# A change to a kernel

A Trainium2 kernel in raw Bass. Each change is traced through the code before it is run; then its result is given, and at the end why.

## The inputs

From the reference program:

~~~python
kernel_name = 'mk_cond_seq_d4_seqx_r8_7ae296'
~~~

The reference program's inputs, by name, type and shape:

~~~text
x: float32 [32, 128, 144]
cond_1152: float32 [32, 144]
L0_cond_g1: float32 [1]
L0_cond_g2: float32 [1]
L0_cond_qkv_w: float32 [432, 144]
L0_cond_qkv_b: float32 [432]
L0_cond_qg: float32 [1]
L0_cond_kg: float32 [1]
L0_cond_proj_w: float32 [144, 144]
L0_cond_proj_b: float32 [144]
L0_cond_fc1_w: float32 [576, 144]
L0_cond_fc1_b: float32 [576]
L0_cond_fc2_w: float32 [144, 576]
L0_cond_fc2_b: float32 [144]
L0_cond_ada_w: float32 [864, 144]
L0_cond_ada_b: float32 [864]
L1_cond_w_qkv: float32 [144, 432]
L1_cond_b_qkv: float32 [432]
L1_cond_w_proj: float32 [144, 144]
L1_cond_b_proj: float32 [144]
L1_cond_w_fc1: float32 [144, 576]
L1_cond_b_fc1: float32 [576]
L1_cond_w_fc2: float32 [576, 144]
L1_cond_b_fc2: float32 [144]
L1_cond_w_ada: float32 [144, 864]
L1_cond_b_ada: float32 [864]
L2_cond_qkv_w: float32 [144, 432]
L2_cond_qkv_b: float32 [432]
L2_cond_out_w: float32 [144, 144]
L2_cond_out_b: float32 [144]
L2_cond_w1: float32 [144, 576]
L2_cond_b1: float32 [576]
L2_cond_w2: float32 [576, 144]
L2_cond_b2: float32 [144]
L2_cond_ada_w: float32 [144, 864]
L2_cond_ada_b: float32 [864]
L3_cond_qkv_w: float32 [144, 432]
L3_cond_qkv_b: float32 [432]
L3_cond_proj_w: float32 [144, 144]
L3_cond_proj_b: float32 [144]
L3_cond_fc1_w: float32 [144, 576]
L3_cond_fc1_b: float32 [576]
L3_cond_fc2_w: float32 [576, 144]
L3_cond_fc2_b: float32 [144]
L3_cond_ada_w: float32 [144, 864]
L3_cond_ada_b: float32 [864]
~~~

## The kernel

This version passes the check below. Parts that the changes do not touch are left out, as marked.

~~~python
from contextlib import ExitStack
import concourse.bass as bass
from concourse import mybir
F32 = mybir.dt.float32
BF16 = mybir.dt.bfloat16
ALU = mybir.AluOpType
ACT = mybir.ActivationFunctionType
AX_X = mybir.AxisListType.X
LAYERS = 4
FLOW = "aaat"
KINDS = "a" * LAYERS
SEQS, TOK, DIM = 32, 128, 144
HEADS = 16
# ... lines 14 to 19 left out
GB = 4
GT = GB * TOK
GROUPS = SEQS // GB
NG = LAYERS * GROUPS
QKM = 96
QKT = 2 * DIM // QKM
# ... lines 26 to 39 left out
CHUNKS = HEADS // CH
STEPS = GB * CHUNKS
# ... lines 42 to 44 left out
def layer_of(g):
    return g // GROUPS
def flow_of(g):
    return FLOW[layer_of(g)]
# ... lines 49 to 62 left out
def uses_of(g):
    J, L = g + 1, g + 2
    early = J < NG and flow_of(J) == "t"
# ... lines 66 to 85 left out
CONSTS = 4 + 1 + QKM // HEADS + 2 + 1 + 1
MASKS = 6 + 4 + 3
PER_GROUP = {
# ... lines 89 to 94 left out
    "qk_done": QKT, "qk_taken": QKT, "qk_high": QKT, "qk_mid": QKT, "qk_low": QKT,
    "v_done": 2, "v_ready": 2,
    "score_done": STEPS, "max_done": STEPS, "max_high": GB, "max_low": GB,
    "mT_done": GB, "mT_copied": GB,
    "st_done": STEPS, "exp_done": STEPS, "pv_done": STEPS,
# ... lines 100 to 104 left out
    "qk_rest": QKT, "qk_sq": QKT, "norm_done": 1, "norm_max": 1, "norm_ln": 1, "norm_exp": 1, "norm_y2": 1, "norm_t": 1,
    "norm_y": 1, "spread_done": QKT, "qk_scaled": QKT,
# ... lines 107 to 125 left out
def blocks_kernel(nc, t, out):
    ctx = ExitStack()
    with ctx:
# ... lines 129 to 158 left out
        part_high = sb("part_high", [QKM, QKT, GT], BF16)
        part_mid = sb("part_mid", [QKM, QKT, GT], BF16)
        part_low = sb("part_low", [QKM, QKT, GT], BF16)
        qk_rest = sb("qk_rest", [QKM, QKT, GT])
# ... lines 163 to 184 left out
        pick = sb("pick", [QKM, QKT, 2 * HEADS])
        spread = sb("spread", [2 * HEADS, 2 * DIM])
        head_gain = sb("head_gain", [2 * HEADS, 1])
        norm_room = sb("norm_room", [128, 2 * HALF_STACK])
        n0 = QKT * GT
        qk_raw = norm_room[0:QKM, 0:n0].rearrange("p (t n) -> p t n", t=QKT)
        norm2 = norm_room[0:2 * HEADS, n0:n0 + GT]
        norm_y = norm_room[0:2 * HEADS, n0 + GT:n0 + 3 * GT].rearrange("p (i n) -> p i n", i=2)
# ... lines 193 to 221 left out
        score_bank = [ps(f"score_bank{i}") for i in range(2)]
        st_bank = [ps(f"st_bank{i}") for i in range(2)]
        o_bank = [ps(f"o_bank{i}") for i in range(2)]
        lin = [ps(f"lin{i}") for i in range(2)]
        mod_banks = (lin, score_bank, st_bank, o_bank)
# ... lines 227 to 235 left out
        def need(eng, name, g, k):
            unit, n = (1, PER_GROUP[name]) if name in PER_GROUP else (16, PER_GROUP_DMA[name])
            if name in TOKEN_ONLY:
                g = g - FIRST_TOKEN_GROUP
            value = unit * (n * g + k + 1)
            if value > 0:
                eng.wait_ge(S[name], value)
# ... lines 243 to 251 left out
        def half_of(g, b, c):
            return c // 2 if flow_of(g) == "a" else b // 2
        def score_columns(s, g, b, c, j, rows):
            at = half_of(g, b, c) * HALF
            room = stack[g % 2][s][at:at + rows, :]
            if flow_of(g) == "a":
# ... lines 258 to 260 left out
        def _(eng):
# ... lines 262 to 279 left out
            def load_gates(g):
                at = first_seq(g)
                for w in range(2):
                    src = gates_dram[layer_of(g), w, at:at + GB].rearrange("b n -> (b n)")
                    eng.dma_start(gates[:, w, :, :].rearrange("p b n -> p (b n)"), src.partition_broadcast(128))\
                       .then_inc(S["gates_loaded"], 16)
            def store_parts(L):
                for i, (part, ready) in enumerate(((part_high, "qk_high"), (part_mid, "qk_mid"),
                                                   (part_low, "qk_low"))):
                    need(eng, ready, L, QKT - 1)
                    if i == 0:
                        need(eng, "stack_loaded", L - 1, STACK_LOADS - 1)
                    for s, T, p0, p1 in ((0, 0, 0, QKM), (0, 1, 0, DIM - QKM), (1, 1, DIM - QKM, QKM), (1, 2, 0, QKM)):
# ... lines 293 to 295 left out
                        r = at[0] * DIM + T * QKM + p0 - s * DIM
# ... lines 297 to 305 left out
            def load_stack(L):
                need(eng, "parts_stored", L, LAST_STORE)
                if flow_of(L) == "a":
                    need(eng, "st_done", L - 2, STEPS - 1)
# ... lines 310 to 329 left out
                    n = i % 2 * TOK
                    eng.dma_start(v_dram[i // 2, :, n:n + TOK, :].rearrange("h t d -> t h d"),
                                  v_tok[:, i, :].rearrange("p (h d) -> p h d", d=HD)).then_inc(S["v_stored"], 16)
                need(eng, "v_stored", J, GB - 1)
                need(eng, "v_mixed", J - 1, 1)
                eng.dma_start(v_mix[:, :, :].rearrange("p (f b) n -> p f (b n)", f=2),
                              v_dram.rearrange("f h t d -> f (h t d)").rearrange("f (r c) -> r f c", r=128))\
                   .then_inc(S["v_loaded"], 16)
            def load_max(g, b):
                need(eng, "mT_copied", g, b)
                if b == 0:
                    need(eng, "stack_loaded", g, STACK_LOADS - 1)
                for f in range(2):
                    at = b // 2 * HALF + f * HEADS
                    row = f * HALF + MAX_ROW
                    eng.dma_start(stack[g % 2][0][row:row + 2, :].rearrange("r (h n) -> r h n", n=GT)
                                  [:, :, b * TOK:(b + 1) * TOK], max_T[at:at + HEADS, b, :]).then_inc(S[f"m_loaded{b}"], 16)
            load_gates(0)
            eng.wait_ge(setup["pads"], 32)
            eng.wait_ge(setup["mods_done"], LAYERS)
            store_parts(0)
            load_stack(0)
            def body(g):
                J, L = g + 1, g + 2
                if g >= 0 and flow_of(g) == "a":
                    load_max(g, 2)
# ... lines 356 to 361 stand in the diff
                    store_parts(L)
# ... lines 363 to 369 stand in the diff
                    return
                need(eng, "x_mlp", g, 1)
                if layer_of(g) == LAYERS - 1:
                    at = first_seq(g)
                    eng.dma_start(out[at:at + GB].rearrange("b t d -> t b d"), x[:, at:at + GB, :])\
                       .then_inc(setup["out"], 16)
                if J < NG:
                    load_gates(J)
            for g in range(-1, NG):
                body(g)
            eng.wait_ge(setup["out"], 16 * GROUPS)
        @block.gpsimd
        def _(eng):
            eng.memset(ident[:, :], 0.0).then_inc(setup["const"], 1)
            eng.memset(pick[:, :, :], 0.0).then_inc(setup["const"], 1)
            eng.memset(spread[:, :], 0.0).then_inc(setup["const"], 1)
            eng.memset(neg_half[:, :], -0.5).then_inc(setup["const"], 1)
            eng.wait_ge(setup["const"], 4)
            eng.affine_select(out=ident[:, :], in_=ident[:, :], compare_op=ALU.not_equal, fill=1.0,
                              base=0, pattern=[[-1, 128]], channel_multiplier=1).then_inc(setup["const"], 1)
            heads = pick[:, :, :].rearrange("p t (s h) -> p t s h", s=2)
            for a in range(QKM // HEADS):
                eng.affine_select(out=heads, in_=heads, compare_op=ALU.not_equal, fill=1.0, base=-a * HEADS,
                                  pattern=[[0, QKT], [0, 2], [-1, HEADS]], channel_multiplier=1)\
                   .then_inc(setup["const"], 1)
                eng.wait_ge(setup["const"], 6 + a)
            eng.affine_select(out=heads[:, :, 0, :], in_=heads[:, :, 0, :], compare_op=ALU.is_ge, fill=0.0,
                              base=DIM - 1, pattern=[[-QKM, QKT], [0, HEADS]], channel_multiplier=-1)\
               .then_inc(setup["const"], 1)
            eng.affine_select(out=heads[:, :, 1, :], in_=heads[:, :, 1, :], compare_op=ALU.is_ge, fill=0.0,
                              base=-DIM, pattern=[[QKM, QKT], [0, HEADS]], channel_multiplier=1)\
               .then_inc(setup["const"], 1)
            rows = spread[:, :].rearrange("m (s d h) -> m s d h", s=2, d=HD)
# ... lines 403 to 411 left out
            for i, first in enumerate((0, HEADS // 2, HALF, HALF + HEADS // 2)):
                eng.affine_select(out=minus, in_=minus, compare_op=ALU.not_equal, fill=-1.0, base=-first,
# ... lines 414 to 424 left out
            def mods_of(g, i):
# ... lines 426 to 429 left out
                eng.tensor_copy(mods[i][:, :, :], mod_main[:, layer_of(g), 2 * i:2 * i + 2, at:at + GB])\
                   .then_inc(S[name], 1)
                eng.tensor_copy(mods_rem[i][:, :, :], mod_rem[:, layer_of(g), 2 * i:2 * i + 2, at:at + GB])\
                   .then_inc(S[name], 1)
            def rstd_of(g, i, h=0):
                piece = Piece(i, h)
                need(eng, ("n1_var", "n2_var")[i], g, piece.var + 2)
                need(eng, ("n1_ready", "n2_ready")[i], g - 1, piece.normed)
                eng.tensor_tensor(rstd[i][:, piece.here], var[i][:, piece.here], neg_half[:, piece.here], ALU.pow)\
                   .then_inc(S[("n1_rstd", "n2_rstd")[i]], 1)
# ... lines 440 to 442 left out
            def lows(L):
                for T in range(QKT):
                    need(eng, "qk_mid", L, T)
                    if T == 0:
                        need(eng, "parts_stored", L - 1, LAST_STORE)
                    eng.tensor_tensor(part_low[:, T, :], qk_rest[:, T, :], part_mid[:, T, :], ALU.subtract)\
                       .then_inc(S["qk_low"], 1)
            def reorder(J):
                need(eng, "stack_loaded", J, STACK_LOADS - 1)
                need(eng, "st_done", J - 2, STEPS - 1)
                for s in range(2):
                    eng.tensor_copy(stack[J % 2][s].rearrange("p (c m) -> p c m", m=TOK),
                                    stage[s].rearrange("p (m c) -> p c m", m=TOK)).then_inc(S["reordered"], 1)
            eng.wait_ge(setup["mods_kept"], 2 * LAYERS + 1)
            mods_of(0, 0)
            rstd_of(0, 0)
            rstd_of(1, 0)
            lows(0)
            def body(g):
                J, L, M = g + 1, g + 2, g + 3
                if L < NG:
                    mods_of(L, 0)
                if g >= 0:
                    mods_of(g, 1)
                if J < NG and flow_of(J) == "t":
                    reorder(J)
                if L < NG and layer_of(L):
                    lows(L)
                if M < NG:
# ... lines 472 to 482 stand in the diff
        @block.scalar
        def _(eng):
            eng.wait_ge(setup["c"], 32)
            eng.activation(c_exp[:, 0, :], cT[:, :], ACT.Exp, scale=-1.0).then_inc(setup["c_exp"], 1)
            eng.activation(c_exp_rem[:, 0, :], cT_rem[0:REM, :], ACT.Exp, scale=-1.0)\
               .then_inc(setup["c_exp"], 1)
            for h in range(4):
                n = SEQS // 4
                eng.dma_start(x[:, h * n:(h + 1) * n, :], t["x"][h * n:(h + 1) * n].rearrange("b t d -> t b d"))\
                   .then_inc(setup["x"], 16)
            eng.dma_start(part_of[:, :], t["part_of"]).then_inc(setup["part_of"], 16)
            eng.wait_ge(setup["stage_clear"], 1 + LAYERS)
            for l in range(LAYERS):
                for r in (0, MID_ROW):
                    src = t[f"h_w{l}"][128:DIM, :].rearrange("(o r) n -> o r n", o=1).broadcast_to([3, REM, W_COLS])
                    eng.dma_start(w_stage[l][r:r + 3 * REM, :], src).then_inc(setup[f"staged{l}"], 16)
                eng.dma_start(w_stage[l][BIAS_ROW:BIAS_ROW + 3, :], t[f"h_w{l}"][DIM, :].partition_broadcast(3))\
                   .then_inc(setup[f"staged{l}"], 16)
                done = setup["weights" if l else "weights_first"]
                eng.dma_start(w_h[l][:, :], t[f"h_w{l}"][0:128, :]).then_inc(done, 16)
                eng.dma_start(w_o[l][:, :], t[f"o_w{l}"][0:128, :]).then_inc(done, 16)
                eng.dma_start(w_o_rem[l][O_ROW:O_ROW + REM + 1, :], t[f"o_w{l}"][128:DIM + 1, :]).then_inc(done, 16)
                eng.dma_start(w_f2[l][:, 0:4, :], t[f"f2_w{l}"][0:512, :].rearrange("(t p) n -> p t n", p=128))\
                   .then_inc(done, 16)
                eng.dma_start(w_f2[l][0:65, 4, :], t[f"f2_w{l}"][512:HIDDEN + 1, :]).then_inc(done, 16)
# ... lines 508 to 515 left out
            def modulated(g, i, h=0):
# ... lines 517 to 525 left out
                flow = "a" if i else flow_of(g)
# ... lines 527 to 538 left out
            def squares(L, T):
                need(eng, "qk_taken", L, T)
                if T == 0:
                    need(eng, "qk_low", L - 1, QKT - 1)
                eng.activation(qk_sq[:, T, :], qk_raw[:, T, :], ACT.Square).then_inc(S["qk_sq"], 1)
            def head_norms(L):
                need(eng, "norm_max", L, 0)
                eng.activation(norm_t[:, 0, :], norm2, ACT.Ln).then_inc(S["norm_ln"], 1)
                need(eng, "norm_ln", L, 0)
                eng.activation(norm_y[:, 0, :], norm_t[:, 0, :], ACT.Exp, scale=-0.5)\
                   .then_inc(S["norm_exp"], 1)
            def high(L, T):
                if T == 0:
                    need(eng, "parts_stored", L - 1, LAST_STORE)
                if layer_of(L) == 0:
                    need(eng, "qk_scaled", L, T)
                    src = qk_raw[:, T, :]
                else:
                    need(eng, "qk_done", L, T)
                    src = score_bank[T % 2][0:QKM, :]
                eng.activation(part_high[:, T, :], src, ACT.Copy).then_inc(S["qk_high"], 1)
            def values(J, h):
                need(eng, "v_done", J, h)
                bank = lin[LIN_BANK[f"V{h}"]][:, 0:2 * DIM]
                if flow_of(J) == "t":
# ... lines 564 to 567 left out
                if h == 0:
                    need(eng, "pv_done", J - 1, STEPS - 1)
# ... lines 570 to 572 left out
            def mixed_values(J):
                need(eng, "v_loaded", J, 0)
                need(eng, "pv_done", J - 1, STEPS - 1)
# ... lines 576 to 579 left out
            def copy_max(g, b):
                need(eng, "mT_done", g, b)
                if g and flow_of(g - 1) == "a":
# ... lines 583 to 608 left out
            for T in range(QKT):
                squares(0, T)
            head_norms(0)
            for T in range(QKT):
                high(0, T)
            def attention(g):
                L = g + 2
                more, normed_heads = L < NG, L < NG and layer_of(L) == 0
                for i in range(STEPS):
                    if g >= 0:
# ... lines 619 to 621 left out
                        else:
                            need(eng, "pv_done", g - 1, i - PBUFS + STEPS)
                        eng.activation(probs[:, i % PBUFS, :], st_bank[i % 2][:, :], ACT.Exp, scale=float(HD) ** -0.5)\
                           .then_inc(S["exp_done"], 1)
# ... lines 626 to 629 left out
                    if i in (3, 4) and g + 1 < NG and flow_of(g + 1) == "t":
                        values(g + 1, i - 3)
                    if i == 5 and g >= 0:
                        copy_max(g, 3)
                    if i in (8, 9, 12) and more:
                        T = (8, 9, 12).index(i)
                        if normed_heads:
                            squares(L, T)
                        else:
                            high(L, T)
                    if i >= 6 and i % 4 == 2 and g >= 0:
                        copy_o(g, (i - 6) // 4)
                    if i >= 10 and i % 4 == 2 and g >= 0:
                        copy_oT(g, (i - 10) // 4)
                if normed_heads:
                    head_norms(L)
                elif g >= 0:
                    first_use("gelu_table", g, GELU[layer_of(g)])
                if g >= 0:
                    copy_o(g, 3)
            def body(g):
                J, L = g + 1, g + 2
                normed_heads = L < NG and layer_of(L) == 0
                late = J < NG and flow_of(J) == "a"
                attention(g)
                if normed_heads and g >= 0:
                    first_use("gelu_table", g, GELU[layer_of(g)])
                if g >= 0:
# ... lines 658 to 672 stand in the diff
                    mixed_values(J)
                for h in range(2 if g >= 0 else 0):
                    half = slice(h * GT // 2, (h + 1) * GT // 2)
                    need(eng, "fc2_done", g - 1, h)
                    for T in range(FCT):
                        need(eng, "fc1_done", g, h * FCT + T)
                        m = FCM[T]
                        eng.activation(gelu[0:m, T, half], lin[LIN_BANK[f"F{h}{T}"]][0:m, 0:GT // 2],
# ... lines 681 to 686 stand in the diff
                    copy_max(J, 0)
                    copy_max(J, 1)
            for g in range(-1, NG):
                body(g)
        @block.vector
        def _(eng):
            eng.memset(stage_room[:, :], 0.0).then_inc(setup["stage_clear"], 1)
            for l in range(LAYERS):
                eng.memset(w_o_rem[l][:, :], 0.0).then_inc(setup["stage_clear"], 1)
            eng.memset(oT_rem[0:O_ROW, :], 0.0).then_inc(setup["ones"], 1)
            for buf in (h1T_rem[0], h1T_rem[1], h2T_rem, oT_rem[O_ROW:128]):
                eng.memset(buf[:, :], 1.0).then_inc(setup["ones"], 1)
            eng.memset(gelu[64:128, FCT - 1, :], 1.0).then_inc(setup["ones"], 1)
            eng.memset(table_use[:, :], 0.0).then_inc(setup["ones"], 1)
            eng.memset(v_aug[:, :, :, :], 1.0).then_inc(setup["ones"], 1)
            eng.wait_ge(setup["c_exp"], 2)
            eng.tensor_scalar(c_exp[:, 1, :], c_exp[:, 0, :], 1.0, None, ALU.add).then_inc(setup["silu"], 1)
            eng.tensor_scalar(c_exp_rem[:, 1, :], c_exp_rem[:, 0, :], 1.0, None, ALU.add).then_inc(setup["silu"], 1)
            eng.memset(silu_rem[:, :], 1.0).then_inc(setup["silu"], 1)
            eng.wait_ge(setup["silu"], 3)
            eng.reciprocal(c_exp[:, 0, :], c_exp[:, 1, :]).then_inc(setup["silu"], 1)
            eng.reciprocal(c_exp_rem[:, 0, :], c_exp_rem[:, 1, :]).then_inc(setup["silu"], 1)
            eng.wait_ge(setup["silu"], 5)
            eng.tensor_tensor(silu[:, :], cT[:, :], c_exp[:, 0, :], ALU.mult).then_inc(setup["silu"], 1)
            eng.tensor_tensor(silu_rem[0:REM, :], cT_rem[0:REM, :], c_exp_rem[:, 0, :], ALU.mult)\
# ... lines 712 to 714 left out
            eng.tensor_scalar(gain[:, :], gain[:, :], float(DIM) ** 0.5, None, ALU.mult).then_inc(setup["picks"], 1)
            eng.tensor_scalar(spread[:, :], spread[:, :], head_gain[:, 0:1], float(HD) ** 0.5, ALU.mult, ALU.mult)\
# ... lines 717 to 721 left out
            def statistics(g, i, h=0):
# ... lines 723 to 735 left out
                if layer_of(g) == 0:
                    eng.tensor_tensor(mean_sq[:, 0, at], moments[i][:, at, 0], moments[i][:, at, 0], ALU.mult)\
# ... lines 738 to 742 left out
                    eng.tensor_scalar(var[i][:, at], mean_sq[:, 1, at], float(DIM), 1e-24, ALU.mult, ALU.max)\
# ... lines 744 to 747 left out
            def normalise(g, i, h=0):
# ... lines 749 to 751 left out
                for b in piece.seqs:
                    if layer_of(g) == 0:
                        ins = eng.tensor_scalar(normed[i][:, b, :], rows_of(g, b), rstd[i][:, b:b + 1], None, ALU.mult)
                    else:
                        ins = eng.tensor_scalar(normed[i][:, b, :], rows_of(g, b), moments[i][:, b, 0:1], rstd[i][:, b:b + 1],
                                                ALU.subtract, ALU.mult)
# ... lines 758 to 763 left out
            def modulated(L):
# ... lines 765 to 769 left out
                for b in range(2, 4):
                    c = (b - 2) * 256
                    eng.tensor_scalar(columns_of(hT_last[0], flow_of(L), b), bank[0:REM_ROWS, c + TOK:c + 2 * TOK]
                                      .rearrange("p (t e) -> p t e", e=BLOCKS),
                                      mods_rem[0][:, 1, b:b + 1], mods_rem[0][:, 0, b:b + 1], ALU.mult, ALU.add)\
                       .then_inc(S["h1_ready_dve"], 1)
                for b in range(2, 4):
                    c = (b - 2) * 256
                    eng.tensor_scalar(columns_of(h1T[L % 2], flow_of(L), b), bank[:, c:c + TOK]
                                      .rearrange("p (t e) -> p t e", e=BLOCKS),
                                      mods[0][:, 1, b:b + 1], mods[0][:, 0, b:b + 1], ALU.mult, ALU.add)\
# ... lines 781 to 808 left out
                                  rem[LOW_ROW:REM_ROWS, tok], ALU.subtract).then_inc(S[done], 1)
            def raw(L, T):
                need(eng, "qk_done", L, T)
                if T == 0:
                    need(eng, "qk_high", L - 1, QKT - 1)
                    need(eng, "qk_rest", L - 1, QKT - 1)
                eng.tensor_copy(qk_raw[:, T, :], score_bank[T % 2][0:QKM, :]).then_inc(S["qk_taken"], 1)
            def head_norms(L):
                need(eng, "norm_done", L, 0)
                need(eng, "norm_y", L - 1, 0)
                eng.tensor_scalar(norm2, score_bank[1][0:2 * HEADS, :], 1e-24, None, ALU.max)\
                   .then_inc(S["norm_max"], 1)
            def newton(L):
                need(eng, "norm_exp", L, 0)
                eng.tensor_tensor(norm_t[:, 1, :], norm_y[:, 0, :], norm_y[:, 0, :], ALU.mult)\
                   .then_inc(S["norm_y2"], 1)
                need(eng, "norm_y2", L, 0)
                eng.scalar_tensor_tensor(out=norm_t[:, 0, :], in0=norm_t[:, 1, :], scalar=-0.5,
                                         in1=norm2, op0=ALU.mult, op1=ALU.mult)\
                   .then_inc(S["norm_t"], 1)
                need(eng, "norm_t", L, 0)
                need(eng, "spread_done", L - 1, QKT - 1)
                eng.scalar_tensor_tensor(out=norm_y[:, 1, :], in0=norm_t[:, 0, :], scalar=1.5,
                                         in1=norm_y[:, 0, :], op0=ALU.add, op1=ALU.mult)\
                   .then_inc(S["norm_y"], 1)
            def fit(L):
# ... lines 835 to 841 stand in the diff
                if T == 0:
                    need(eng, "qk_low", L - 1, QKT - 1)
                if layer_of(L) == 0:
                    eng.tensor_tensor(qk_rest[:, T, :], qk_raw[:, T, :], part_high[:, T, :], ALU.subtract)\
                       .then_inc(S["qk_rest"], 1)
                else:
                    eng.tensor_tensor(qk_rest[:, T, :], score_bank[T % 2][0:QKM, :],
                                      part_high[:, T, :], ALU.subtract).then_inc(S["qk_taken"], 1)
                need(eng, "qk_taken" if layer_of(L) else "qk_rest", L, T)
                if T == 0:
                    need(eng, "parts_stored", L - 1, LAST_STORE)
                eng.tensor_copy(part_mid[:, T, :], qk_rest[:, T, :]).then_inc(S["qk_mid"], 1)
            def mid_or_raw(L, T):
                if layer_of(L) == 0:
                    raw(L, T)
                else:
                    mid(L, T)
            def maximum(g, i):
                b, c = divmod(i, CHUNKS)
                need(eng, "score_done", g, i)
                if c == 0:
                    need(eng, "max_low", g - 1, b)
                eng.tensor_reduce(maxima[:, b, CH * c:CH * c + CH],
                                  score_bank[i % 2][:, :].rearrange("p (h k) -> p h k", h=CH), AX_X, ALU.max)\
                   .then_inc(S["max_done"], 1)
            def split_max(g, b):
# ... lines 868 to 875 left out
            def divide(g, b):
# ... lines 877 to 884 left out
                eng.tensor_tensor(o_tok[:, b % 2, :].rearrange("p (h d) -> p h d", d=HD), o[:, :, 0:HD],
                                  o_recip[:, b % 2, :].rearrange("p (h r) -> p h r", r=1)
                                  .broadcast_to([128, HEADS, HD]), ALU.mult).then_inc(S["o_normed"], 1)
            def residual(g, h, which):
# ... lines 889 to 899 left out
                eng.tensor_tensor(gated[:, h, :], lin[LIN_BANK[f"{use}{h}"]][:, 0:2 * DIM],
                                  gates[:, which, 2 * h:2 * h + 2, :].rearrange("p b n -> p (b n)"), ALU.mult)\
# ... lines 902 to 909 left out
            for l in range(LAYERS):
# ... lines 911 to 916 left out
                eng.tensor_scalar(w_h_rem[l][:, :], w_parts[:, 0, :], part_of[:, 0:1], None, ALU.mult)\
# ... lines 918 to 922 left out
                eng.scalar_tensor_tensor(out=w_h_rem[l][:, :], in0=w_parts[:, 1, :], scalar=part_of[:, 1:2],
                                         in1=w_h_rem[l][:, :], op0=ALU.mult, op1=ALU.add)\
                   .then_inc(setup["split"], 1)
                eng.wait_ge(setup["split"], 7 * l + 6)
                eng.scalar_tensor_tensor(out=w_h_rem[l][:, :], in0=w_rest, scalar=part_of[:, 2:3],
                                         in1=w_h_rem[l][:, :], op0=ALU.mult, op1=ALU.add)\
                   .then_inc(setup["split"], 1)
                eng.wait_ge(setup["mods_done"], l + 1)
                for main, n, bank in ((mod_main, 128, mod_banks[l][0][:, 0:128]),
# ... lines 932 to 937 left out
                    else:
                        eng.tensor_scalar(d[:, 0, 1, :], v[:, 0, 1, :], 1.0, gain[0:n, 0:1], ALU.add, ALU.mult)
                        ins = eng.tensor_scalar(d[:, 1, 1, :], v[:, 1, 1, :], 1.0, gain[0:n, 1:2], ALU.add, ALU.mult)
# ... lines 941 to 950 left out
            for T in range(QKT):
# ... lines 952 to 954 left out
            fit(0)
            for T in range(QKT):
                mid(0, T)
            def body(g):
                J, L, M = g + 1, g + 2, g + 3
                normed_heads = L < NG and layer_of(L) == 0
                if g >= 0:
                    for i in range(AHEAD, STEPS):
# ... lines 963 to 967 left out
                if L < NG:
                    last_parts(L, 0)
                if g >= 0:
                    divide(g, 0)
                if L < NG:
                    mid_or_raw(L, 0)
                    mid_or_raw(L, 1)
                if g >= 0:
                    divide(g, 1)
                if L < NG:
                    mid_or_raw(L, 2)
                if M < NG:
                    statistics(M, 0)
                if normed_heads:
                    head_norms(L)
                if g >= 0:
                    divide(g, 2)
                if M < NG and not normed_heads:
                    normalise(M, 0)
                if normed_heads:
                    newton(L)
                if g >= 0:
                    residual(g, 0, 0)
                    divide(g, 3)
                    statistics(g, 1, 0)
# ... lines 993 to 998 stand in the diff
                if g >= 0:
                    residual(g, 1, 0)
                    last_parts(g, 1, 0)
                    statistics(g, 1, 1)
                if J < NG:
                    maximum(J, 0)
                if g >= 0:
                    normalise(g, 1, 1)
                if J < NG:
# ... lines 1008 to 1019 stand in the diff
                body(g)
        @block.tensor
        def _(eng):
            def bank_of(use, g):
                before = USE_BEFORE[use, g]
                if before is not None:
                    _, name, k = LIN_USES[before[0]]
                    need(eng, name, before[1], k)
                return lin[LIN_BANK[use]]
            eng.wait_ge(setup["silu"], 7)
            for l in range(LAYERS):
                eng.wait_ge(setup[f"ada{l}"], 32)
                shifts, rows = mod_banks[l]
                for j, k in enumerate((0, 1, 3, 4)):
                    for m, c0, c1 in ((128, 0, k * DIM), (REM, 128, k * DIM + 128)):
                        o = shifts[0:m, c0 + j * SEQS:c0 + (j + 1) * SEQS]
                        eng.matmul(o, w_ada[l][:, c1:c1 + m], silu[:, :], start=True, stop=False)
                        eng.matmul(o, w_ada_rem[l][:, c1:c1 + m], silu_rem[:, :], start=False, stop=True)
                for w in range(2):
                    o = rows[0:SEQS, w * DIM:(w + 1) * DIM]
                    c1 = (2 + 3 * w) * DIM
                    eng.matmul(o, silu[:, :], w_ada[l][:, c1:c1 + DIM], start=True, stop=False)
                    ins = eng.matmul(o, silu_rem[:, :], w_ada_rem[l][:, c1:c1 + DIM], start=False, stop=True)
                ins.then_inc(setup["mods_done"], 1)
            eng.wait_ge(setup["mods_kept"], 2 * LAYERS)
            eng.matmul(lin[0][0:REM_ROWS, :], copier[:, :], mod_last[:, :, :, :].rearrange("p l i b -> p (l i b)"),
                       start=True, stop=True).then_inc(setup["mods_done"], 1)
            def flip_rows(g, i, h):
                use = ("T1_", "T2_")[i] + str(h)
                need(eng, ("n1_ready", "n2_ready")[i], g, Piece(i, 0 if i == 0 else h).ready)
                bank = bank_of(use, g)
                for b in (0, 1):
                    src = normed[i][:, 2 * h + b, :]
                    eng.transpose(bank[:, b * 256:b * 256 + TOK], src[:, 0:128], ident[:, :])
                    ins = eng.transpose(bank[0:REM_ROWS, b * 256 + TOK:(b + 1) * 256],
                                        normed_last[i][:, 2 * h + b, :], ident[:, :])
                ins.then_inc(S[("t1_done", "t2_done")[i]], 1)
            def queries_keys(L, T, long=True, short=True):
                bank = score_bank[T % 2][0:QKM, :]
                l = layer_of(L)
                cols = slice(W_QK + T * QKM, W_QK + (T + 1) * QKM)
                if long:
                    if T == 0:
                        need(eng, "h1_ready_act", L, 3)
                        need(eng, "h1_ready_dve", L, 3)
# ... lines 1065 to 1071 stand in the diff
                if short:
                    if T == 0:
                        need(eng, "h1_parts", L, 3)
                    eng.matmul(bank, w_h_rem[l][:, cols], h1T_rem[L % 2][:, :], start=False, stop=True)\
                       .then_inc(S["qk_done"], 1)
            def head_norms(L):
                need(eng, "qk_taken", L, 1)
                for T in range(QKT):
                    need(eng, "qk_sq", L, T)
                    ins = eng.matmul(score_bank[1][0:2 * HEADS, :], pick[:, T, :], qk_sq[:, T, :], start=T == 0,
                                     stop=T == QKT - 1)
                ins.then_inc(S["norm_done"], 1)
# ... lines 1084 to 1094 stand in the diff
                l = layer_of(J)
                for b in range(2):
                    tok = slice((2 * h + b) * TOK, (2 * h + b + 1) * TOK)
                    o = bank[:, b * DIM:(b + 1) * DIM]
                    cols = slice(W_V, W_V + DIM)
                    eng.matmul(o, h1T[J % 2][:, tok], w_h[l][:, cols], start=True, stop=False)
                    ins = eng.matmul(o, h1T_rem[J % 2][:, tok], w_h_rem[l][:, cols], start=False, stop=True)
                ins.then_inc(S["v_done"], 1)
            def scores(g, i):
                b, c = divmod(i, CHUNKS)
                if i == 0 and flow_of(g) == "a":
                    need(eng, "stack_loaded", g, STACK_LOADS - 1)
                elif i == 0:
                    need(eng, "reordered", g, 1)
# ... lines 1109 to 1116 stand in the diff
                    ins = eng.matmul(score_bank[i % 2][:, j * TOK:(j + 1) * TOK],
                                     score_columns(0, g, b, c, j, MAX_ROW), score_columns(1, g, b, c, j, MAX_ROW),
                                     start=True, stop=True)
                ins.then_inc(S["score_done"], 1)
            def flip_max(g, b):
                need(eng, "max_low", g, b)
                bank_of(f"mT{b}", g)
                n = b // 2 * HALF + 2 * HEADS
                eng.transpose(lin_b[LIN_BANK[f"mT{b}"]][0:n, 0:TOK], max_parts[:, b, 0:n], ident_b[:, :])\
                   .then_inc(S["mT_done"], 1)
            def shifted_scores(g, i):
                b, c = divmod(i, CHUNKS)
                if c == 0 and flow_of(g) == "a":
                    need(eng, f"m_loaded{b}", g, 1)
                elif c == 0:
                    need(eng, "mT_copied", g, b)
                if i >= 2:
# ... lines 1134 to 1139 stand in the diff
                                     start=True, stop=flow_of(g) == "a")
                    if flow_of(g) == "t":
                        e, at = CH * c + j, half_of(g, b, c) * HALF
                        ins = eng.matmul(o, minus_row[at:at + HALF, e:e + 1].broadcast_to([HALF, TOK]),
                                         max_T[at:at + HALF, b, :], start=False, stop=True)
                ins.then_inc(S["st_done"], 1)
            def weighted_values(g, i):
                b, c = divmod(i, CHUNKS)
                need(eng, "exp_done", g, i)
                if c == 0:
                    need(eng, "v_ready" if flow_of(g) == "a" else "v_mixed", g, b // 2)
                    if b >= 2:
                        need(eng, "o_normed", g, b - 2)
                    else:
                        need(eng, "o_normed", g - 1, b + 2)
                for j in range(CH):
                    ins = eng.matmul(o_bank[b % 2][32 * j:32 * j + 32, c * TOK:(c + 1) * TOK],
                                     v_aug[:, b, CH * c + j, :], probs[:, i % PBUFS, j * TOK:(j + 1) * TOK],
                                     start=True, stop=True)
                ins.then_inc(S["pv_done"], 1)
            def o_to_tokens(g, b):
                need(eng, "o_copied", g, b)
                for c in range(CHUNKS):
                    ins = eng.transpose(o_bank[b % 2][:, c * TOK:(c + 1) * TOK],
                                        o_feat[:, b % 2, c * TOK:(c + 1) * TOK], ident[:, :])
                ins.then_inc(S["o_tok_done"], 1)
# ... lines 1166 to 1172 left out
            def project(g, h):
                need(eng, "oT_ready", g, 2 * h + 1)
                bank = bank_of(f"PJ{h}", g)
                l = layer_of(g)
# ... lines 1177 to 1182 left out
            def up(g, h):
# ... lines 1184 to 1187 left out
                l = layer_of(g)
# ... lines 1189 to 1200 left out
            def down(g, b):
# ... lines 1202 to 1204 left out
                l = layer_of(g)
# ... lines 1206 to 1224 left out
            for T in range(QKT):
                queries_keys(0, T)
            head_norms(0)
            spread_norms(0)
            def attention(g):
                L = g + 2
                more = L < NG
                for i in range(STEPS + LAG):
                    if i < STEPS and g >= 0:
                        shifted_scores(g, i)
                        if i + AHEAD < STEPS:
# ... lines 1236 to 1244 left out
                    if i in (3, 4) and g + 1 < NG and flow_of(g + 1) == "t":
                        values(g + 1, i - 3)
                    if i == 5 and g >= 0:
                        flip_max(g, 3)
                    if more:
                        if i in (5, 6):
                            queries_keys(L, i - 5, short=False)
                        if i == 8:
                            queries_keys(L, 0, long=False)
                            queries_keys(L, 1, long=False)
                        if i == 11:
                            queries_keys(L, 2)
                        if i == 13 and layer_of(L) == 0:
                            head_norms(L)
                    if g >= 0:
                        if i in (8, 12, 16):
                            o_to_tokens(g, i // 4 - 2)
                        if i in (10, 14):
                            flip_o(g, (i - 10) // 4)
                        if i == 16:
                            project(g, 0)
            def body(g):
                J, L = g + 1, g + 2
                late = J < NG and flow_of(J) == "a"
                attention(g)
# ... lines 1270 to 1276 stand in the diff
                if g >= 0:
                    flip_o(g, 3)
                    project(g, 1)
                    flip_rows(g, 1, 0)
                if late:
                    values(J, 1)
                ahead = iter(range(AHEAD))
                def some_scores(n):
                    if J < NG:
                        for _ in range(n):
                            scores(J, next(ahead))
                if g < 0:
                    some_scores(AHEAD)
                    flip_max(J, 0)
                    flip_max(J, 1)
                    return
                some_scores(2)
# ... lines 1294 to 1299 stand in the diff
                some_scores(1)
                for T in up(g, 1):
                    some_scores(1)
                down(g, 2)
                some_scores(1)
                if J < NG:
                    flip_max(J, 0)
                down(g, 3)
                some_scores(2)
                if J < NG:
                    flip_max(J, 1)
            for g in range(-1, NG):
                if g == 0:
                    eng.wait_ge(setup["weights"], 16 * 5 * (LAYERS - 1))
                    eng.wait_ge(setup["split"], 7 * LAYERS)
                body(g)
def kernel(**inputs):
    import numpy as np
    import concourse.bacc as bacc
    from concourse.bass_utils import run_bass_kernel_spmd
    names = {
        0: ("qkv_w", "qkv_b", "proj_w", "proj_b", "fc1_w", "fc1_b", "fc2_w", "fc2_b", "ada_w", "ada_b"),
        1: ("w_qkv", "b_qkv", "w_proj", "b_proj", "w_fc1", "b_fc1", "w_fc2", "b_fc2", "w_ada", "b_ada"),
        2: ("qkv_w", "qkv_b", "out_w", "out_b", "w1", "b1", "w2", "b2", "ada_w", "ada_b"),
        3: ("qkv_w", "qkv_b", "proj_w", "proj_b", "fc1_w", "fc1_b", "fc2_w", "fc2_b", "ada_w", "ada_b"),
    }
# ... lines 1326 to 1356 left out
~~~

## The check

Each version is built for the chip and then run in the instruction-level simulator with its race detector on. The run must end, and the outputs must be finite and agree with the reference within bounds. A version can fail by a data race, a semaphore race, a deadlock, NaN or inf, wrong values, a read of memory that it has not written, or a refusal by the build. The simulator fills memory that was never written with NaN and refuses most reads of bytes that still belong to an earlier tile.

## Change 1, to the kernel above

~~~diff
--- before.py
+++ after.py
@@ -356,6 +356,10 @@
                     load_max(g, 3)
                 if J < NG and flow_of(J) == "t":
                     mix_values(J)
+                first = g >= 0 and L < NG and layer_of(L) == 0
+                if first:
+                    load_max(J, 0)
+                    load_max(J, 1)
                 if L < NG:
                     if L == FIRST_TOKEN_GROUP:
                         mask_on(L)
@@ -363,7 +367,7 @@
                     if L == 1:
                         eng.wait_ge(setup["split"], 7 * LAYERS)
                     load_stack(L)
-                if J < NG and flow_of(J) == "a":
+                if J < NG and flow_of(J) == "a" and not first:
                     load_max(J, 0)
                     load_max(J, 1)
                 if g < 0:
@@ -472,11 +476,15 @@
                     rstd_of(M, 0)
                 if g >= 0:
                     rstd_of(g, 1, 0)
-                if L < NG and not layer_of(L):
+                if g >= 0:
+                    rstd_of(g, 1, 1)
+                if L < NG and not layer_of(L) and g < 0:
                     lows(L)
                 if g >= 0:
-                    rstd_of(g, 1, 1)
                     add_mlp(g, 0)
+                if L < NG and not layer_of(L) and g >= 0:
+                    lows(L)
+                if g >= 0:
                     add_mlp(g, 1)
             for g in range(-1, NG):
                 body(g)
@@ -658,15 +666,12 @@
                     copy_oT(g, 2)
                 if late:
                     values(J, 0)
-                if normed_heads:
-                    high(L, 0)
-                    high(L, 1)
                 if g >= 0:
                     copy_oT(g, 3)
-                if normed_heads:
-                    high(L, 2)
-                if g >= 0:
                     modulated(g, 1, 0)
+                else:
+                    for T in range(QKT):
+                        high(L, T)
                 if late:
                     values(J, 1)
                 if J < NG and not late:
@@ -681,6 +686,9 @@
                                        GELU[layer_of(g)]).then_inc(S["gelu_ready"], 1)
                     if h == 0:
                         modulated(g, 1, 1)
+                    if h == 1 and normed_heads:
+                        for T in range(QKT):
+                            high(L, T)
                 if g >= 0:
                     first_use("exp_table", g, ACT.Exp)
                 if J < NG:
@@ -835,7 +843,7 @@
                 for T in range(QKT):
                     need(eng, "spread_done", L, T)
                     need(eng, "qk_sq", L, T)
-                    eng.tensor_tensor(qk_raw[:, T, :], qk_raw[:, T, :], score_bank[T % 2][0:QKM, :], ALU.mult)\
+                    eng.tensor_tensor(qk_raw[:, T, :], qk_raw[:, T, :], st_bank[T % 2][0:QKM, :], ALU.mult)\
                        .then_inc(S["qk_scaled"], 1)
             def mid(L, T):
                 need(eng, "qk_high", L, T)
@@ -993,6 +1001,7 @@
                     normalise(g, 1, 0)
                 if normed_heads:
                     normalise(M, 0)
+                if normed_heads and g < 0:
                     fit(L)
                     for T in range(QKT):
                         mid(L, T)
@@ -1008,12 +1017,17 @@
                     maximum(J, 1)
                 if g >= 0:
                     last_parts(g, 1, 1)
+                if g >= 0 and normed_heads:
+                    fit(L)
+                if g >= 0:
                     residual(g, 0, 1)
                 if J < NG:
                     for i in range(2, AHEAD):
                         maximum(J, i)
                         if i % CHUNKS == CHUNKS - 1:
                             split_max(J, i // CHUNKS)
+                        if g >= 0 and normed_heads and 8 <= i < 8 + QKT:
+                            mid(L, i - 8)
                 if g >= 0:
                     residual(g, 1, 1)
             for g in range(-1, NG):
@@ -1065,7 +1079,7 @@
                     if T < 2:
                         need(eng, "max_done", L - 2, STEPS - 2 + T)
                         if L == 1:
-                            need(eng, "qk_scaled", 0, QKT - 1)
+                            need(eng, ("qk_taken", "norm_max")[T], 0, (QKT - 1, 0)[T])
                     else:
                         need(eng, "qk_taken", L, 0)
                     eng.matmul(bank, w_h[l][:, cols], h1T[L % 2][:, :], start=True, stop=False)
@@ -1084,11 +1098,13 @@
             def spread_norms(L):
                 need(eng, "norm_y", L, 0)
                 for T in range(QKT):
-                    if T == 0:
-                        need(eng, "qk_taken", L, 2)
+                    if T < 2 <= L:
+                        need(eng, "exp_done", L - 2, STEPS - 2 + T)
+                    if T < 2 and L == 1:
+                        need(eng, "qk_scaled", 0, (2, 1)[T])
                     if T == 2:
                         need(eng, "qk_scaled", L, 0)
-                    eng.matmul(score_bank[T % 2][0:QKM, :], spread[:, T * QKM:(T + 1) * QKM], norm_y[:, 1, :],
+                    eng.matmul(st_bank[T % 2][0:QKM, :], spread[:, T * QKM:(T + 1) * QKM], norm_y[:, 1, :],
                                start=True, stop=True).then_inc(S["spread_done"], 1)
             def values(J, h):
                 bank = bank_of(f"V{h}", J)
@@ -1109,8 +1125,10 @@
                 if i >= 2:
                     need(eng, "max_done", g, i - 2)
                 elif g + 1 < NG:
-                    name = "qk_taken" if layer_of(g + 1) else "qk_scaled"
-                    need(eng, name, g + 1, (2, 1)[i])
+                    if i == 1 and layer_of(g + 1) == 0:
+                        need(eng, "norm_max", g + 1, 0)
+                    else:
+                        need(eng, "qk_taken", g + 1, (2, 1)[i])
                 else:
                     need(eng, "max_done", g - 1, i - 2 + STEPS)
                 for j in range(CH):
@@ -1134,6 +1152,8 @@
                     need(eng, "exp_done", g, i - 2)
                 else:
                     need(eng, "exp_done", g - 1, i - 2 + STEPS)
+                    if g + 1 < NG and layer_of(g + 1) == 0:
+                        need(eng, "qk_scaled", g + 1, (2, 1)[i])
                 for j in range(CH):
                     o = st_bank[i % 2][:, j * TOK:(j + 1) * TOK]
                     ins = eng.matmul(o, score_columns(1, g, b, c, j, HALF), score_columns(0, g, b, c, j, HALF),
@@ -1270,7 +1290,7 @@
                 if g >= 0:
                     flip_o(g, 2)
                     o_to_tokens(g, 3)
-                if L < NG and layer_of(L) == 0:
+                if g < 0:
                     spread_norms(L)
                 if late:
                     values(J, 0)
@@ -1294,6 +1314,8 @@
                 for T in up(g, 0):
                     pass
                 flip_rows(g, 1, 1)
+                if L < NG and layer_of(L) == 0:
+                    spread_norms(L)
                 down(g, 0)
                 some_scores(1)
                 down(g, 1)
~~~

### Trace

1. Hunks in diff order.
 - sync: for g = 0..5 (`layer_of(L) == 0`, L = 2..7), `load_max(J, 0/1)` moves ahead of `store_parts(L)` and `load_stack(L)`. It touches `stack[J % 2]` and `m_loaded0/1`.
 - gpsimd: `rstd_of(g, 1, 1)` moves up. For g >= 0, `lows(L)` moves between `add_mlp(g, 0)` and `add_mlp(g, 1)`.
 - scalar: for g >= 0, `high(L, T)` moves after the h == 1 gelu. For g = -1 it stays between the two `values`.
 - vector: `fit` reads `st_bank[T % 2]`. For g >= 0, `fit(L)` moves after `last_parts(g, 1, 1)`, and `mid(L, i - 8)` follows `maximum(J, i)`.
 - tensor: waits change in `queries_keys`, `spread_norms`, `scores` and `shifted_scores`. `spread_norms` writes `st_bank`, and for g >= 0 it runs after `flip_rows(g, 1, 1)`.

2. Sync. `load_max(J, 0)` needs `mT_copied(J, 0)` and `stack_loaded(J)`. For g = 0, J = 1, the stack was loaded in body(-1). Could `mT_copied(1, 0)` depend on the store of L = 2, which now follows it? The chain is scores(1, 0..3), `maximum`, `split_max(1, 0)`, `flip_max`, `copy_max`. Scalar issues `high(2, T)` before `copy_max`, and that needs `parts_stored(1)`, whose store was issued in body(-1). At g = 5 it needs `parts_stored(6)` from body(4). At g = 6, L = 8 is layer 1, so the old order returns. At g = -1 `first` is False, so the `split` wait for L == 1 is untouched. No cycle passes through the sync queue.

3. The next body needs `m_loaded2` from `load_max(g + 1, 2)`, behind `load_stack(L)` and `x_mlp(g, 1)`. `load_stack(L)` waits for `st_done(L - 2)`, which is st_done(g), finished in attention(g). All its producers belong to body g, so it clears.

4. `AHEAD` is left out, but the tensor body issues 2 + 1 + 1 + FCT + 1 + 2 scores before its iterator ends. FC1 has four 128-row tiles plus a fifth (`w_f2[l][:, 0:4]`, then tile 4), so FCT = 5 and the total is 12. GB = 4 with 16 heads and 128-wide slots in a 512-column bank gives CH = 4 and STEPS = 16. Hence i = 8, 9, 10 all fall below 12, and three `mid` calls are issued.

5. `st_bank` on first use. `spread_norms(0)` has no bank wait for T = 0, 1. Does an unread modulation result sit there, since `mod_banks[2]` is `st_bank`? Tensor waits for `mods_kept >= 2 * LAYERS`, and vector reaches `newton(0)` only after its layer loop. `need(norm_y, 0, 0)` is therefore behind both, and scalar's earlier work is behind `norm_exp`. The Trainium skill's PSUM page states that ScalarE and VectorE queues are strict FIFO. T = 2 waits for `qk_scaled(0, 0)` before reusing bank 0. Ordered.

6. `spread_norms(1)`: `T < 2 <= L` is false. T = 0 waits for `qk_scaled(0, 2)`, value 3, the last reader of bank 0 (T = 0 and 2). T = 1 waits for `qk_scaled(0, 1)`, value 2, the last reader of bank 1. T = 2 waits for `qk_scaled(1, 0)`, value 4. No exponent read has happened at that point.

7. `spread_norms(L)` for L = 2, body 0: it waits for `exp_done(0, 14)`, value 15, and `exp_done(0, 15)`, value 16, the last readers of `st_bank[0]` and `st_bank[1]`. The last case, L = 7, waits on exp_done(5, 14/15). Then `shifted_scores(g + 1, 0)` adds `qk_scaled(g + 2, 2)` and i = 1 adds `qk_scaled(g + 2, 1)`. For group 0 that means qk_scaled(1, 2) = 6; for group 6, qk_scaled(7, 2) = 24. Group 7 has layer_of(8) = 1 and no spread between. The PSUM page demands ordering per bank and quadrant; each write after a vector or scalar read of a st bank has it.

8. `score_bank` with the `qk_scaled` waits gone. Who reads last? Bank 0 is read by `raw(L, 0)` and `raw(L, 2)`; bank 1 by `raw(L, 1)` and then `norm_max`. `scores(J, 0)` waits for `qk_taken(L, 2)`, `scores(J, 1)` for `norm_max(L, 0)`. `queries_keys(1, 0)` waits for `qk_taken(0, 2)` and T = 1 for `norm_max(0, 0)`. `head_norms` on tensor keeps `qk_taken(L, 1)`. For layers above 0, i = 1 still takes `qk_taken(., 1)`. The removed `qk_taken(L, 2)` wait in `spread_norms` guarded only `score_bank[0]`, which it no longer writes.

9. Deadlock around `fit`. Tensor stops in `spread_norms(2)` at T = 2 until `qk_scaled(2, 0)`. Vector before `fit(2)` needs scores(1, 0) and (1, 1), issued by `some_scores(2)` before `up(g, 0)`. It also needs `last_parts(g, 1, 1)`, fed by `flip_rows(g, 1, 1)`, issued before the spread, and scalar's `modulated(g, 1, 1)`. Scalar reaches that after the h = 0 gelu, fed by `up(g, 0)`, also earlier. `down(g, 0)`, which follows the spread, is needed first by `residual(g, 0, 1)`, after `fit`. It closes.

10. Deadlock around `mid(2, 0)`. Vector has done `maximum(1, 8)` and waits for `qk_high(2, 0)`. Scalar needs all five h = 1 gelus first. Score 8 is the fifth score of the `up(g, 1)` loop (2, 3, then 4..8), so FC1 work left there waits on no later maximum. `scores(1, 9)` needs max_done(1, 7), and scores 10 and 11 need 8 and 9; vector has supplied 8 and gives 9 after `mid(2, 0)`. The bodies of `up` and `down` are partly left out; their lin uses keep their tensor order, and `residual(g, 0, 1)` needs only `fit`, itself satisfied before `down(g, 0)`.

11. Gpsimd: `add_mlp(0, 0)` needs `residual(0, 0, 1)`, before the mids. `lows(2)` needs qk_mid(2, 0..2). `add_mlp(0, 1)` needs `residual(0, 1, 1)`, after them. The order matches vector's. The earlier `rstd_of(g, 1, 1)` needs `statistics(g, 1, 1)`, ahead of all of it.

12. SBUF reuse through the delay. `raw(L + 1, 0)` overwrites `qk_raw` after `qk_high(L, 2)` and `qk_rest(L, 2)`. `squares(L + 1, 0)` needs `qk_low(L, 2)`, from body g. `norm_y[:, 1]` is rewritten after `spread_done(L - 1, 2)`. `high` waits for `parts_stored(L - 1)`. The `qk_raw` room belongs to `norm_room`, but the last late fit is g = 5, long before the token layer.

13. Conditions and operands: g = -1 calls `spread_norms(1)` once and returns before the new call. Vector's `fit` runs once by its two conditions, and scalar's `high` likewise. `fit` has one PSUM input, `st_bank`, and one SBUF input, which the PSUM page permits.

14. No fault found. The riskiest new access is the spread matmul in the st banks: `exp_done(L - 2, 14/15)` closes it before and `qk_scaled(g + 1, 2/1)` closes it after. The left-out lin bank table is the remaining uncertainty. The forecast is that the version passes.

Verdict before the run: it passes the check (chance of passing: 88 in 100).

### Result

The version passed the check. It also gave the right result on a Trainium2 chip.

## Why change 1 passed

A near version deadlocked:

~~~text
DeadlockException: Deadlock detected!
simulate(): machine quiescent with 5 timeline(s) still parked — deadlock:
  Core 0: SP waits for DVE, DVE waits for PE, PE waits for SP.
  Core 0: SP is stuck at I-138 (DMACopy, kernel.py:305): qk_mid (Sem122) is 6 and must be >= 9. DVE I-8797 (TensorCopy, kernel.py:857) would add 1, but comes 712 instructions after I-7612, where DVE is stuck; 71 more instructions would add to it.
  Core 0: DVE is stuck at I-7612 (EventSemaphore, just before kernel.py:868): score_done (Sem126) is 28 and must be >= 29. PE I-14622 (Matmult, kernel.py:1132) would add 1, but comes 8 instructions after I-14613, where PE is stuck; 483 more instructions would add to it.
[cut]
~~~

From that version to this one:

~~~diff
--- before.py
+++ after.py
@@ -357,4 +357,8 @@
                 if J < NG and flow_of(J) == "t":
                     mix_values(J)
+                first = g >= 0 and L < NG and layer_of(L) == 0
+                if first:
+                    load_max(J, 0)
+                    load_max(J, 1)
                 if L < NG:
                     if L == FIRST_TOKEN_GROUP:
@@ -364,5 +368,5 @@
                         eng.wait_ge(setup["split"], 7 * LAYERS)
                     load_stack(L)
-                if J < NG and flow_of(J) == "a":
+                if J < NG and flow_of(J) == "a" and not first:
                     load_max(J, 0)
                     load_max(J, 1)
@@ -1023,7 +1027,6 @@
                         if i % CHUNKS == CHUNKS - 1:
                             split_max(J, i // CHUNKS)
-                    if g >= 0 and normed_heads and i == 8:
-                        for T in range(QKT):
-                            mid(L, T)
+                        if g >= 0 and normed_heads and 8 <= i < 8 + QKT:
+                            mid(L, i - 8)
                 if g >= 0:
                     residual(g, 1, 1)
~~~

The easiest break is losing a group's middle parts. `store_parts(L)` needs `qk_mid` at 3(L + 1), so for L = 2 it needs 9. For g >= 0 the only source in layer 0 is `mid(L, i - 8)` under `8 <= i < 8 + QKT`, inside `for i in range(2, AHEAD)`. With `AHEAD` at 12, i takes 8, 9 and 10, giving T = 0, 1, 2.

The near version had `if g >= 0 and normed_heads and i == 8:` at the loop's own indentation, so it was tested once, after the loop, with i left at 11. No `mid` ran for L = 2 to 7. The message fits. `score_done` is 28 = 16 + 12, which gives `AHEAD` = 12. `qk_mid` is 6, from groups 0 and 1. I-8797 plus 71 more make 72 increments, exactly 3 for each of groups 8 to 31; the 18 of groups 2 to 7 do not exist.

SP stops for 9, PE waits for SP (likely at `m_loaded0` for group 1), and DVE waits for `score_done` 29.

The rule comes from the code and the message: a wait needs its increments issued. In the passing version `high(2, T)` depends on `fit(2)` and on h = 1 gelu work queued with no need of a later maximum, so the three calls can finish.

The trace in hindsight. The forecast was right. Step 4 decided it: it derived `AHEAD` as 12 and placed i = 8, 9 and 10 inside the loop, and the near run's `score_done` of 28 confirms that 12. Step 10 then showed that the first `mid` does not block the scores it stands among. One clause of step 10 is too narrow: `residual(g, 0, 1)` does not need only `fit`, since it also reads what `down` leaves in the lin bank, as step 9 says; the verdict does not change. Step 4 inferred FCT = 5 from the weight tiles, and steps 5 and 10 rested partly on left-out lines: the vector start-up order, and the bodies of `up` and `down`. The pass and the chip run settle the doubt over the lin bank table for this check's input.

To carry over. When calls are moved into or beside a Python loop that builds the kernel, check by indentation and by the loop variable's real range that each call is issued for every group, and compare the total increments with what the waits expect.
